# A change to a kernel

A Trainium2 kernel in raw Bass. Each change is traced through the code before it is run; then its result is given, and at the end why.

## The inputs

From the reference program:

~~~python
kernel_name = 'mk_macaron_d2_jaxref_r8_82a42d'
~~~

The reference program's inputs, by name, type and shape:

~~~text
L0_attn_x: float32 [8, 1024, 128]
L0_attn_Wq: float32 [128, 128]
L0_attn_Wk: float32 [128, 128]
L0_attn_Wv: float32 [128, 128]
L0_attn_Wo: float32 [128, 128]
L0_ffn_router_w: float32 [8, 128]
L0_ffn_lora_down: float32 [8, 16, 128]
L0_ffn_lora_up: float32 [8, 128, 16]
L1_attn_W_DQ: float32 [128, 32]
L1_attn_b_DQ: float32 [32]
L1_attn_W_UQ: float32 [32, 1024]
L1_attn_b_UQ: float32 [1024]
L1_attn_W_DKV: float32 [128, 32]
L1_attn_b_DKV: float32 [32]
L1_attn_W_UK: float32 [32, 1024]
L1_attn_b_UK: float32 [1024]
L1_attn_W_UV: float32 [32, 1024]
L1_attn_b_UV: float32 [1024]
L1_attn_W_QR: float32 [32, 256]
L1_attn_b_QR: float32 [256]
L1_attn_W_KR: float32 [128, 32]
L1_attn_b_KR: float32 [32]
L1_attn_W_O: float32 [1024, 128]
L1_attn_b_O: float32 [128]
L1_ffn_weight: float32 [128, 128]
L1_ffn_bias: float32 [128]
~~~

## The kernel

This version passes the check below. Parts that the changes do not touch are left out, as marked.

~~~python
import itertools
from contextlib import ExitStack
import numpy as np
import concourse.bass as bass
from concourse import mybir
F32 = mybir.dt.float32
F32R = mybir.dt.float32r
F16 = mybir.dt.float16
BF16 = mybir.dt.bfloat16
I32 = mybir.dt.int32
ALU = mybir.AluOpType
ACT = mybir.ActivationFunctionType
AX_X = mybir.AxisListType.X
P = 128
B, T, C = 8, 1024, 128
NT = T // P
HALF = T // 2
LN_EPS = 1e-5
E, R = 8, 16
W = 64
H0, D0 = 16, 8
NB = T // W
HB = NB // 2
REP = 4
QUADS = H0 // 4
G = H0 // 2
VP = 3
VW = VP * 2 * D0 + 1
P_GAIN = 2.0 ** 14
PADT = W + T
QB = 32
NQ = C // QB
NH, DK, DC, DR = 8, 128, 32, 32
KR = DC + DR
QR = 3 * DC
QUARTER = T // 4
SCALE1 = 1.0 / float(np.sqrt(DK + DR))
class Count:
    def __init__(self, sem):
        self.sem, self.n, self.value = sem, 0, {}
    def up(self, key):
        self.n += 1
        self.value[key] = self.n
        return self.sem, 1
    def at(self, key):
        return self.sem, self.value.get(key, 1)
class Rehearsal:
    def _none(self, *args, **kw):
        return self
# ... lines 50 to 52 left out
class Engine:
    def __init__(self, engine):
        self.engine, self.seen = engine, {}
    def wait_ge(self, sem, value):
        if self.seen.get(sem.name, 0) < value:
            self.seen[sem.name] = value
            self.engine.wait_ge(sem, value)
class TensorE(Engine):
    def __init__(self, engine):
        super().__init__(engine)
        self.matmul, self.transpose = engine.matmul, engine.transpose
class ScalarE(Engine):
    def __init__(self, engine):
        super().__init__(engine)
        self.activation = engine.activation
class VectorE(Engine):
    def __init__(self, engine):
        super().__init__(engine)
        self.tensor_copy, self.memset, self.reciprocal = engine.tensor_copy, engine.memset, engine.reciprocal
        self.tensor_tensor, self.tensor_scalar = engine.tensor_tensor, engine.tensor_scalar
        self.tensor_reduce, self.scalar_tensor_tensor = engine.tensor_reduce, engine.scalar_tensor_tensor
        self.bn_stats, self.bn_aggr = engine.bn_stats, engine.bn_aggr
class GpSimdE(Engine):
    def __init__(self, engine):
        super().__init__(engine)
        self.tensor_copy, self.memset = engine.tensor_copy, engine.memset
        self.tensor_tensor, self.tensor_scalar = engine.tensor_tensor, engine.tensor_scalar
STAGES = "awbcmd"
def last_norm(stage, b):
    if b >= 2:
        return stage, b - 2
    i = STAGES.index(stage)
    return (STAGES[i - 1], B - 2 + b) if i else None
def window_plan():
    PARTS = {"turn": 3, "once": 3, "q": 2, "k": 2, "v": 3, "out": 4}
    had = {}
    def start(item, j):
        before = had.get(j)
        had[j] = item
        return [item, j, before, 0]
    def part_of(run):
        run[3] += 1
        return tuple(run[:3]), run[3]
    def projections(hb):
        return ([("once", hb, w) for w in range(2)]
                + [(kind, hb, q) for q in range(QUADS) for kind in ("q", "k")]
                + [("v", hb, i) for i in range(2)])
# ... lines 100 to 103 left out
    units = 2 * B * NB
    waiting, outs, active, norm, steps = [], [], {}, None, []
    for i in range(units + 24):
        now = {"norm": None, "parts": []}
# ... lines 108 to 113 left out
        if norm:
            norm[1] += 1
            now["norm"] = tuple(norm)
            if norm[1] == 8:
                waiting.append(("turn", norm[0], 0))
                norm = None
        for j in (6, 7):
# ... lines 121 to 127 left out
        for j in (6, 7):
            if j not in active and (outs or waiting) and (i % 2 == j % 2 or len(active) == 0):
                active[j] = start((outs or waiting).pop(0), j)
                now["parts"].append(part_of(active[j]))
        if i % 2 == 1 and i >= 7 and (i - 7) // 2 < B * NB and (i - 7) // 2 % 4 == 3:
            outs.append(("out", (i - 7) // 8, 0))
        steps.append(now)
    assert not (waiting or outs or active)
    return opening, steps
ROW_LEAD = 11
PIPELINE = 13
Q_BUFS, P_BUFS = 3, 8
def low_rank_plan():
    U = B * NH
    PARTS = {"query": 3, "shift": 2, "o": 2, "turn": 2, "cq": 4, "key": 5, "const": 2, "value": 2,
             "back": 2, "proj": 2}
    had, banks = {}, itertools.cycle((6, 7))
    def begin(item):
        j = next(banks)
        before = had.get(j)
        had[j] = item
        return [item, j, before, 1]
    def prepare(b):
        return ([(kind, b, i) for kind in ("turn", "cq", "key") for i in range(2)]
                + [("const", b, 0), ("value", b, 0)])
    def regular(g):
        for kind, i, at in (("query", 0, -13), ("query", 1, -9), ("shift", 0, -6), ("shift", 1, -2), ("o", 0, 13)):
            u, rest = divmod(g - at, NT)
            if rest == 0 and 0 <= u < U:
                return kind, u, i
        return None
    opening = []
    for item in [("bias", 0, 0)] + prepare(0):
        if item[0] == "bias":
            opening.append(((item, None, None), 1))
            continue
        run = begin(item)
        for part in range(1, PARTS[item[0]] + 1):
            opening.append((tuple(run[:3]), part))
    steps, running, waiting = [], [], []
    g = -PIPELINE
    while g < NT * U + 10 or running or waiting:
        early, late = [], []
        b, r = divmod(g, NT * NH)
        if 0 <= b < B - 1:
            if r < 8:
                early.append(((("norm", b + 1, r + 1), None, None), 1))
            elif r == 8:
                early.append(((("bias", b + 1, 0), None, None), 1))
                waiting += prepare(b + 1)
        if r == 8 and 1 <= b <= B:
            waiting += [("back", b - 1, i) for i in range(4)] + [("proj", b - 1, i) for i in range(2)]
        for run in running:
            run[3] += 1
            early.append((tuple(run[:3]), run[3]))
        running = [run for run in running if run[3] < PARTS[run[0][0]]]
        item = regular(g)
        if item is None and waiting and (g % NT in (0, 1, 4) or g >= NT * U):
            item = waiting.pop(0)
        if item:
            run = begin(item)
            late.append((tuple(run[:3]), 1))
            running.append(run)
        steps.append((g, early, late))
        g += 1
    return opening, steps
def build_program(nc, x_in, w128, w_mla, w64, w33, w1, consts, spread_in, out):
    ctx = ExitStack()
    with ctx:
        def sb(name, shape, dt, where=ctx):
            return where.enter_context(nc.sbuf_tensor(name, shape, dt))
        def new_sem(name):
            return ctx.enter_context(nc.semaphore(name))
        counts = []
        def signal(name):
            counts.append(Count(new_sem(name)))
            return counts[-1]
        pair = [ctx.enter_context(nc.psum_tensor(f"pair{i}", [P, 1024], F32)) for i in range(4)]
        def bank(j):
            return pair[j // 2][:, (j % 2) * 512:(j % 2) * 512 + 512]
# ... lines 208 to 215 left out
        mv = sb("mv", [P, 2, NT, 2], F32)
        veps = sb("veps", [P, 2, NT], F32)
        rstd = sb("rstd", [P, 2, NT], F32)
        y = sb("y", [P, 2, NT, C], F32)
        mean_neg = sb("mean_neg", [P, 2, NT], F32)
# ... lines 221 to 236 left out
        neg_key, neg_query, neg_weight = (cst[:, o + 2 + E + i:o + 3 + E + i] for i in range(3))
        at = [0]
        def cut(n, src=Wt, rows=P):
            a = at[0]
            at[0] += n
            return src[0:rows, a:a + n]
# ... lines 243 to 249 left out
        b_keys = cut(1)
        w_ffn = cut(C)
        b_dq = Wt[0:QR, at[0]:at[0] + 1]
# ... lines 253 to 275 left out
        at[0] = 0
# ... lines 277 to 281 left out
        def quantised_tiles(label):
            with ExitStack() as own:
                step, ra, rc = (sb(f"{label}_{n}", [P, nb, QB], F32, own) for n in ("step", "even", "odd"))
                tq = sb(f"{label}_tq", [P, 2, nb, QB], F32, own)
                amax, rscale = (sb(f"{label}_{n}", [P, nb], F32, own) for n in ("amax", "rscale"))
                scale = sb(f"{label}_scale", [P, 2, nb], F32, own)
                xd = sb(f"{label}_xd", [P, 2, nb, QB], F32, own)
                xdT = sb(f"{label}_xdT", [P, 2, T], F32, own)
                return step, ra, rc, tq, amax, rscale, scale, xd, xdT
# ... lines 291 to 293 left out
        low = ExitStack()
        eye_r = sb("eye_r", [P, P], F32R, low)
        w_high = sb("w_high", [QR + 2, NH, KR + 1], F32R, low)
        w_query = sb("w_query", [QR + 2, NH, 2 * KR], F32R, low)
        w_const = sb("w_const", [QR + 2, NH], F32R, low)
        w_out = sb("w_out", [P, 2, C], F32, low)
        bo_row = sb("bo_row", [1, C], F32, low)
        bo_all = sb("bo_all", [P, C], F32, low)
        cq_raw = sb("cq_raw", [QR, HALF], F32, low)
        cq_hi = sb("cq_hi", [QR, HALF], F32R, low)
        cq = sb("cq", [QR + 2, 2, T], F32R, low)
        key_raw = sb("key_raw", [P, HALF], F32, low)
        key_hi = sb("key_hi", [P, HALF], F32R, low)
        key_hl = sb("key_hl", [P, 2, T], F32R, low)
        key_h1 = sb("key_h1", [KR + 2, 2, T], F32R, low)
        values = sb("values", [P, 2, NT, DC], F32, low)
        ones_col = sb("ones_col", [P, DC], F32, low)
        ccol = sb("ccol", [P, 2, NT, NH], F32, low)
        q_hi = sb("q_hi", [P, Q_BUFS, T], F32R, low)
        q_low = sb("q_low", [KR + 2, Q_BUFS, T], F32R, low)
        amax1 = sb("amax", [P, 2, 2, NT], F32, low)
        shift = sb("shift", [P, 2, 3, 4], F32, low)
        shift_cols = sb("shift_cols", [P, 2, 4, KR + 2], F32R, low)
        prob1 = sb("prob1", [P, P_BUFS, 1024], F32, low)
        oT1 = sb("oT1", [P, 2, HALF], F32, low)
        o_rsum = sb("o_rsum", [P, 2, 4, 2], F32, low)
        o_all = yT[:, 4:8, :].rearrange("p b c -> p (b c)")[:, 0:2 * NT * NH * DC].rearrange(
# ... lines 321 to 327 left out
        K_BANKS, PVB, ROW_BANKS, MISC = (0, 1, 2), 3, (4, 5), 6
        S_BANKS, T_BANKS, O_BANK = (0, 1, 2), (3, 4), 5
        O = bank(O_BANK)[:, 0:G * VW].rearrange("p (g v) -> p g v", g=G)
# ... lines 331 to 337 left out
        stats_done, mv_done, rstd_done = signal("norm_stats"), signal("norm_mv"), signal("norm_rstd")
        mean_done, centred = signal("norm_mean_negated"), signal("norm_centred_by_act")
        y_dve, y_act = signal("norm_y_by_dve"), signal("norm_y_by_act")
        x_dve, x_pool = signal("x_updated_by_dve"), signal("x_updated_by_pool")
        turned, featured = signal("features_turned"), signal("features_copied")
        def x_updated(stage, b):
            i = STAGES.index(stage)
            if i == 0:
                return x_landed[b]
            return x_dve.at((STAGES[i - 1], b))
        def y_ready(stage, b):
            return (y_act if stage in "cd" and b >= 2 else y_dve).at((stage, b))
        def norm_stats(e, stage, b, first, last):
            k = b % 2
            if first == 0:
                e.wait_ge(*x_updated(stage, b))
                if last_norm(stage, b):
                    e.wait_ge(*y_ready(*last_norm(stage, b)))
            for t in range(first, last):
                ins = e.bn_stats(stats[:, k, t, :], x[:, b * NT + t, :])
            if last == NT:
                ins.then_inc(*stats_done.up((stage, b)))
        def norm_aggregate(e, stage, b):
            k = b % 2
            e.wait_ge(*stats_done.at((stage, b)))
            for t in range(NT):
                ins = e.bn_aggr(mv[:, k, t, :], stats[:, k, t, :])
            ins.then_inc(*mv_done.up((stage, b)))
        def norm_begin_dve(e, stage, b):
            norm_stats(e, stage, b, 0, NT)
            norm_aggregate(e, stage, b)
        def y_free(stage, b):
            before = last_norm(stage, b)
            if before is None:
                return None
            if before[0] in "cd":
                return scaled.at(before)
            return turned.at((*before, 1))
        def norm_scale(e, stage, b, first, last):
            k = b % 2
            if first == 0:
                e.wait_ge(*rstd_done.at((stage, b)))
                if y_free(stage, b):
                    e.wait_ge(*y_free(stage, b))
            for t in range(first, last):
                ins = e.tensor_scalar(y[:, k, t, :], x[:, b * NT + t, :], mv[:, k, t, 0:1],
                                      rstd[:, k, t:t + 1], ALU.subtract, ALU.mult)
            if last == NT:
                ins.then_inc(*y_dve.up((stage, b)))
        def norm_pool(e, stage, b, negate=False):
            k = b % 2
            e.wait_ge(*mv_done.at((stage, b)))
            e.tensor_scalar(veps[:, k, :], mv[:, k, :, 1], LN_EPS, None, ALU.add).then_inc(*mean_done.up((stage, b, 0)))
            e.wait_ge(*mean_done.at((stage, b, 0)))
            e.tensor_tensor(rstd[:, k, :], veps[:, k, :], halfneg[:, :], ALU.pow).then_inc(*rstd_done.up((stage, b)))
            if negate:
                e.tensor_scalar(mean_neg[:, k, :], mv[:, k, :, 0], -1.0, None, ALU.mult).then_inc(
                    *mean_done.up((stage, b, 1)))
        def norm_act(e, stage, b):
            k = b % 2
            e.wait_ge(*mean_done.at((stage, b, 1)))
            e.wait_ge(*y_free(stage, b))
            for t in range(NT):
                e.activation(y[:, k, t, :], x[:, b * NT + t, :], ACT.Identity,
                             bias=mean_neg[:, k, t:t + 1]).then_inc(*centred.up((stage, b, t)))
            e.wait_ge(*rstd_done.at((stage, b)))
            for t in range(NT):
                e.wait_ge(*centred.at((stage, b, t)))
                ins = e.activation(y[:, k, t, :], y[:, k, t, :], ACT.Copy, scale=rstd[:, k, t:t + 1])
            ins.then_inc(*y_act.up((stage, b)))
        logits_done, gate_steps, exp_done = signal("gate_logits"), signal("gate_steps"), signal("gate_exp")
        spread_gates, up_done, mixed = signal("gates_spread"), signal("up_weights_gated"), signal("experts_mixed")
# ... lines 410 to 448 left out
        def act_gated(e, L):
            for b in range(B):
                for half in range(2):
                    j = 2 * (b % 2) + half
                    e.wait_ge(*turned.at((L, b, half)))
                    e.activation(yT[:, b, W + half * HALF:W + (half + 1) * HALF], bank(j), ACT.Copy).then_inc(
                        *featured.up((L, b, half)))
            e.wait_ge(*gate_steps.at((L, "d")))
            e.activation(gate_buf[:, 10, 3:4], gate_buf[:, 10, 2:3], ACT.Exp).then_inc(*exp_done.up(L))
        def pool_gated(e, L, n_early):
            for b in range(1 if L == "b" else 0, B):
                norm_pool(e, L, b)
            for b in range(n_early):
                norm_pool(e, {"a": "w", "b": "c"}[L], b)
        def dve_gated(e, L, n_early):
# ... lines 464 to 477 left out
            e.wait_ge(*gate_steps.at((L, "logit")))
            e.tensor_reduce(top[:, 0:1], logit, AX_X, ALU.max).then_inc(*gate_steps.up((L, "top")))
            e.wait_ge(*gate_steps.at((L, "top")))
            e.scalar_tensor_tensor(out=eq1, in0=logit, scalar=top[:, 0:1], in1=expert_rank,
                                   op0=ALU.is_equal, op1=ALU.mult).then_inc(*gate_steps.up((L, "eq1")))
            e.wait_ge(*gate_steps.at((L, "eq1")))
            e.tensor_reduce(wm1, eq1, AX_X, ALU.max).then_inc(*gate_steps.up((L, "wm1")))
# ... lines 485 to 547 left out
        def window_bank_free(e, before):
            if before is None:
                return
            kind, a, i = before
            if kind in ("once", "v"):
                e.wait_ge(*part_dve.at(before))
            elif kind == "out":
                e.wait_ge(*x_dve.at(("w out", a)))
            elif kind == "turn":
                e.wait_ge(*featured.at(("w", a, 1)))
            else:
                e.wait_ge(*part_act.at(before))
# ... lines 560 to 695 left out
        def window_queries_ready(e, hb):
            e.wait_ge(*(part_pool if hb else part_dve).at(("q", hb, QUADS - 1)))
# ... lines 698 to 847 left out
        def dve_scale(e, key, src, n_rows, amax, scale, rscale):
            e.tensor_reduce(amax, src, AX_X, ALU.max, apply_absolute_value=True).then_inc(*q_steps.up((key, "amax")))
            e.wait_ge(*q_steps.at((key, "amax")))
            e.tensor_scalar(scale, amax, 1.0 / 7.5, 1e-30, ALU.mult, ALU.max).then_inc(*q_steps.up((key, "scale")))
            e.wait_ge(*q_steps.at((key, "scale")))
            e.reciprocal(rscale, scale).then_inc(*q_steps.up((key, "recip")))
        def pool_scale(e, key, src, n_rows, rscale, tq):
            e.wait_ge(*q_steps.at((key, "recip")))
            e.tensor_tensor(tq, src, rscale.unsqueeze(2).broadcast_to([P, n_rows, QB]), ALU.mult).then_inc(
                *scaled.up(key))
# ... lines 858 to 874 left out
        def pool_dequantise(e, key, a, scale, dst, n_rows):
            e.wait_ge(*q_steps.at((key, "round")))
            e.tensor_tensor(dst, a, scale.unsqueeze(2).broadcast_to([P, n_rows, QB]), ALU.mult).then_inc(
                *dequant.up(key))
        def dve_quantised(e, L):
            step, ra, rc, tq, amax, rscale, scale, xd, xdT = quant[L]
            def scale_batch(b):
                k = b % 2
                e.wait_ge(*y_ready(L, b))
                if b:
                    e.wait_ge(*scaled.at((L, b - 1) if b > 1 or L == "d" else "w"))
                if b >= 2:
                    e.wait_ge(*dequant.at((L, b - 2)))
                dve_scale(e, (L, b), y[:, k].rearrange("p t (b k) -> p (t b) k", k=QB), nb, amax[:, :],
                          scale[:, k], rscale[:, :])
# ... lines 890 to 899 left out
            for b in range(B + 1):
# ... lines 901 to 911 left out
                if b:
                    e.wait_ge(*x_updated(L, b - 1))
                    for half in range(2):
# ... lines 915 to 918 left out
                        e.scalar_tensor_tensor(out=xs, in0=bank(j).rearrange("p (t c) -> p t c", c=C), scalar=0.5,
                                               in1=xs, op0=ALU.mult, op1=ALU.add).then_inc(
                            *x_dve.up((L, b - 1, half)))
                    x_dve.value[L, b - 1] = x_dve.n
        def pool_quantised(e, L):
            step, ra, rc, tq, amax, rscale, scale, xd, xdT = quant[L]
            def scale_batch(b):
                k = b % 2
                if b >= 2:
                    e.wait_ge(*q_steps.at(((L, b - 2), "round")))
                pool_scale(e, (L, b), y[:, k].rearrange("p t (b k) -> p (t b) k", k=QB), nb, rscale[:, :], tq[:, k])
# ... lines 930 to 944 left out
        def act_quantised(e, L):
# ... lines 946 to 949 left out
            for b in range(B):
# ... lines 951 to 955 left out
                for half in range(2):
                    e.wait_ge(*xd_turned.at((L, b, half)))
                    e.activation(xdT[:, k, half * HALF:(half + 1) * HALF], bank(2 * k + half), ACT.Copy).then_inc(
                        *xd_copied.up((L, b, half)))
        def pe_quantised(e, L):
# ... lines 961 to 990 left out
                                       stop=True, skip_group_check=True)
                    ins.then_inc(*products.up((L, b, half)))
        opening_m, plan_m = low_rank_plan()
        total = B * NH * NT
        set_low, mla_built = signal("low_rank_constants"), signal("low_rank_weights")
        mla_product = signal("low_rank_weight_products")
        cq_done, cq_raw_done, cq_hi_done = signal("cq_product"), signal("cq_raw"), signal("cq_high")
        cq_ready = signal("cq_ready")
        key_done, key_raw_done, key_hi_done = signal("key_product"), signal("key_raw"), signal("key_high")
        keys_done, const_done, const_ready = signal("keys_ready"), signal("query_constant"), signal("ccol_ready")
        value_done, value_ready, bias_added = signal("value_product"), signal("value_ready"), signal("x_bias_added")
        query_done, q_hi_done, q_lo_done = signal("query_product"), signal("query_high"), signal("query_low")
        row_scored, row_maxed, row_topped = signal("row_scores"), signal("row_half_maxima"), signal("row_maxima")
        shift_steps, shift_turned, shift_ready = signal("shift_steps"), signal("shift_turned"), signal("shift_rows")
        key_scored, key_exp, pv_done = signal("key_scores"), signal("key_exponentials"), signal("weighed_values")
# ... lines 1006 to 1009 left out
        def low_bank_free(e, before):
# ... lines 1011 to 1017 left out
                e.wait_ge(*shift_ready.at((a, i)))
            elif kind == "o":
                e.wait_ge(*o_ready.at(a))
            elif kind == "turn":
                e.wait_ge(*featured.at(("m", a, i)))
            elif kind == "cq":
                e.wait_ge(*cq_raw_done.at((a, i)))
            elif kind == "key":
                e.wait_ge(*key_raw_done.at((a, i)))
            elif kind == "const":
                e.wait_ge(*const_ready.at(a))
            elif kind == "value":
                e.wait_ge(*value_ready.at(a))
            elif kind == "back":
                e.wait_ge(*back_ready.at((a, i)))
            else:
                e.wait_ge(*x_dve.at(("m", a, i)))
        def pe_low_part(e, item, j, before, part):
# ... lines 1036 to 1040 left out
            if kind == "query":
                b, h = divmod(a, NH)
                e.wait_ge(*cq_ready.at((b, 1)))
                e.matmul(bank(j), w_query[:, h, :], cq[:, b % 2, sl], start=True, stop=True,
                         skip_group_check=True).then_inc(*query_done.up((a, i)))
            elif kind == "shift":
                e.wait_ge(*shift_steps.at((a, i, 4)))
# ... lines 1048 to 1074 left out
            elif kind == "cq":
                e.wait_ge(*featured.at(("m", a, 1)))
                e.matmul(bank(j)[0:QR, :], w_dq, yT[:, a % 2, W + i * HALF:W + (i + 1) * HALF], start=True, stop=True,
                         skip_group_check=True).then_inc(*cq_done.up((a, i)))
            elif kind == "key":
                e.matmul(bank(j), w_keys, yT[:, a % 2, W + i * HALF:W + (i + 1) * HALF], start=True, stop=True,
                         skip_group_check=True).then_inc(*key_done.up((a, i)))
            elif kind == "const":
                e.wait_ge(*cq_ready.at((a, 1)))
                for t in range(NT):
                    ins = e.matmul(bank(j)[:, t * NH:(t + 1) * NH], cq[:, a % 2, t * P:(t + 1) * P], w_const[:, :],
# ... lines 1086 to 1095 left out
        def queries_free(e, u):
            if u >= Q_BUFS:
                e.wait_ge(*key_scored.at((NT * (u - Q_BUFS) + NT - 1, 1)))
        def act_low_part(e, item, j, before, part):
            kind, a, i = item
            sl = slice(i * HALF, (i + 1) * HALF)
            if kind == "query" and part == 2:
                e.wait_ge(*query_done.at((a, i)))
                queries_free(e, a)
                e.activation(q_hi[:, a % Q_BUFS, sl], bank(j), ACT.Copy).then_inc(*q_hi_done.up((a, i)))
            elif kind == "shift" and part == 2:
                e.wait_ge(*shift_turned.at((a, i)))
                queries_free(e, a)
                e.activation(q_low[KR:KR + 2, a % Q_BUFS, sl], bank(j)[KR:KR + 2, :], ACT.Copy).then_inc(
                    *shift_ready.up((a, i)))
            elif kind == "turn" and part == 2:
                e.wait_ge(*turned.at(("m", a, i)))
                e.activation(yT[:, a % 2, W + i * HALF:W + (i + 1) * HALF], bank(j), ACT.Copy).then_inc(
                    *featured.up(("m", a, i)))
            elif kind == "cq" and part == 2:
                e.wait_ge(*cq_done.at((a, i)))
                if a or i:
                    e.wait_ge(*cq_ready.at((a, i - 1) if i else (a - 1, 1)))
                e.activation(cq_raw[:, :], bank(j)[0:QR, :], ACT.Identity, bias=b_dq).then_inc(
                    *cq_raw_done.up((a, i)))
            elif kind == "key" and part == 2:
                e.wait_ge(*key_done.at((a, i)))
                if a or i:
                    e.wait_ge(*keys_done.at((a, i - 1, 1) if i else (a - 1, 1, 1)))
                e.activation(key_raw[:, :], bank(j), ACT.Identity, bias=b_keys).then_inc(*key_raw_done.up((a, i)))
            elif kind == "back" and part == 2:
                e.wait_ge(*back_turned.at((a, i)))
                if a:
                    e.wait_ge(*projected.at((a - 1, 1)))
                e.activation(o_allT[:, 2 * i:2 * i + 2].rearrange("p t g q -> p (t g q)"), bank(j), ACT.Copy).then_inc(
                    *back_ready.up((a, i)))
        def dve_low_part(e, item, j, before, part):
            kind, a, i = item
            k = a % 2
            sl = slice(i * HALF, (i + 1) * HALF)
            if kind == "norm":
                if i in (1, 2):
                    norm_stats(e, "m", a, 4 * (i - 1), 4 * i)
                elif i == 3:
                    norm_aggregate(e, "m", a)
                elif i in (7, 8):
                    norm_scale(e, "m", a, 4 * (i - 7), 4 * (i - 6))
            elif kind == "query" and part == 3:
                e.wait_ge(*q_hi_done.at((a, i)))
                queries_free(e, a)
                e.tensor_tensor(q_low[0:KR, a % Q_BUFS, sl], bank(j)[0:KR, :], q_hi[0:KR, a % Q_BUFS, sl],
                                ALU.subtract).then_inc(*q_lo_done.up((a, i)))
            elif kind == "o" and part == 2:
                b, h = divmod(a, NH)
# ... lines 1150 to 1157 left out
                e.tensor_tensor(o_all[:, b % 2, :, h * DC:(h + 1) * DC].rearrange("p (q t) c -> p q t c", q=4),
                                turned_o[:, 0], o_rsum[:, k].unsqueeze(3).broadcast_to([P, 4, 2, DC]),
                                ALU.mult).then_inc(*o_ready.up(a))
            elif kind == "proj" and part == 2:
                xs = x[:, a * NT + 4 * i:a * NT + 4 * i + 4, :]
                e.wait_ge(*projected.at((a, i)))
                e.wait_ge(*bias_added.at(a))
                e.tensor_tensor(xs, bank(j).rearrange("p (t c) -> p t c", t=4), xs, ALU.add).then_inc(
                    *x_dve.up(("m", a, i)))
                x_dve.value["m", a] = x_dve.n
            elif kind == "cq" and part == 3:
                e.wait_ge(*cq_raw_done.at((a, i)))
                if a or i:
                    e.wait_ge(*cq_ready.at((a, i - 1) if i else (a - 1, 1)))
                e.tensor_copy(cq_hi[:, :], cq_raw[:, :]).then_inc(*cq_hi_done.up((a, i)))
            elif kind == "cq" and part == 4:
                e.wait_ge(*cq_hi_done.at((a, i)))
                if a >= 2:
                    e.wait_ge(*query_done.at((NH * (a - 1) - 1, 1)))
                e.scalar_tensor_tensor(out=cq[0:QR, k, sl], in0=cq_hi[:, :].bitcast(F32), scalar=neg_query[0:QR],
                                       in1=cq_raw[:, :], op0=ALU.mult, op1=ALU.add).then_inc(*cq_ready.up((a, i)))
            elif kind == "key" and part == 3:
                e.wait_ge(*key_raw_done.at((a, i)))
                if a or i:
                    e.wait_ge(*keys_done.at((a, i - 1, 1) if i else (a - 1, 1, 1)))
                e.tensor_copy(key_hi[:, :], key_raw[:, :]).then_inc(*key_hi_done.up((a, i)))
            elif kind == "key" and part == 4:
                e.wait_ge(*key_hi_done.at((a, i)))
                if a >= 2:
                    e.wait_ge(*key_scored.at((64 * (a - 1) - 1, 1)))
                e.scalar_tensor_tensor(out=key_hl[:, k, sl], in0=key_hi[:, :].bitcast(F32), scalar=neg_key,
                                       in1=key_raw[:, :], op0=ALU.mult, op1=ALU.add).then_inc(
                    *keys_done.up((a, i, 0)))
            elif kind == "key" and part == 5:
                e.tensor_copy(key_h1[0:KR, k, sl], key_raw[0:KR, :]).then_inc(*keys_done.up((a, i, 1)))
            elif kind == "const" and part == 2:
                e.wait_ge(*const_done.at(a))
                if a >= 2:
                    e.wait_ge(*shift_steps.at((NH * (a - 1) - 1, 1, 4)))
                e.tensor_copy(ccol[:, k], bank(j)[:, 0:NT * NH].rearrange("p (t h) -> p t h", t=NT)).then_inc(
                    *const_ready.up(a))
# ... lines 1199 to 1201 left out
                    e.wait_ge(*pv_done.at(2 * NH * (a - 1) - 1))
                e.tensor_copy(values[:, k, :, 0:DC], bank(j)[:, 0:NT * DC].rearrange("p (t c) -> p t c", t=NT)
                              ).then_inc(*value_ready.up(a))
        def pool_low_part(e, item, j, before, part):
            kind, a, i = item
            if kind == "norm" and i == 3:
                norm_pool(e, "m", a)
            elif kind == "bias":
                xs = x[:, a * NT:(a + 1) * NT, :]
                e.wait_ge(*y_ready("m", a))
                e.wait_ge(*mla_built.at("bo"))
                e.tensor_tensor(xs, xs, bo_all[:, :].unsqueeze(1).broadcast_to([P, NT, C]), ALU.add).then_inc(
                    *bias_added.up(a))
        def pe_row_scores(e, r, i):
            u, t = divmod(r, NT)
            b, k = u // NH, u % Q_BUFS
            e.wait_ge(*q_hi_done.at((u, t // 4)))
            if u % NH == t == 0:
                e.wait_ge(*keys_done.at((b, 1, 1)))
            if r:
                e.wait_ge(*row_maxed.at((r - 1, i)))
            e.matmul(bank(ROW_BANKS[i]), q_hi[:, k, t * P:(t + 1) * P], key_hl[:, b % 2, i * HALF:(i + 1) * HALF],
                     start=True, stop=True, skip_group_check=True).then_inc(*row_scored.up((r, i)))
        def dve_row_max(e, r, i):
            u, t = divmod(r, NT)
            e.wait_ge(*row_scored.at((r, i)))
            if u >= 2:
                e.wait_ge(*row_topped.at((u - 2, t // 4)))
            e.tensor_reduce(amax1[:, u % 2, i, t:t + 1], bank(ROW_BANKS[i]), AX_X, ALU.max).then_inc(
                *row_maxed.up((r, i)))
        def dve_row_top(e, u, i):
            ts4 = slice(4 * i, 4 * i + 4)
            e.wait_ge(*row_maxed.at((NT * u + 4 * i + 3, 1)))
            if u:
                e.wait_ge(*shift_steps.at((u - 1, i, 1)))
            e.tensor_tensor(shift[:, i, 0, :], amax1[:, u % 2, 0, ts4], amax1[:, u % 2, 1, ts4], ALU.max).then_inc(
                *row_topped.up((u, i)))
        def pool_shift(e, u, i):
            b, h = divmod(u, NH)
            ts4 = slice(4 * i, 4 * i + 4)
            top, mc, sk = (shift[:, i, n, :] for n in range(3))
            c = ccol[:, b % 2, ts4, h]
            e.wait_ge(*row_topped.at((u, i)))
            e.wait_ge(*const_ready.at(b))
            if u:
                e.wait_ge(*shift_steps.at((u - 1, i, 4)))
            e.tensor_tensor(mc, top, c, ALU.add).then_inc(*shift_steps.up((u, i, 1)))
            e.wait_ge(*shift_steps.at((u, i, 1)))
            e.tensor_tensor(sk, c, mc, ALU.subtract).then_inc(*shift_steps.up((u, i, 2)))
            e.wait_ge(*shift_steps.at((u, i, 2)))
            if u:
                e.wait_ge(*shift_turned.at((u - 1, i)))
            e.tensor_copy(shift_cols[:, i, :, KR], sk).then_inc(*shift_steps.up((u, i, 3)))
            e.wait_ge(*shift_steps.at((u, i, 3)))
            e.tensor_tensor(shift_cols[:, i, :, KR + 1], sk, shift_cols[:, i, :, KR], ALU.subtract).then_inc(
                *shift_steps.up((u, i, 4)))
        def pe_key_scores(e, g, half):
# ... lines 1259 to 1269 left out
            e.matmul(bank(j), key_h1[:, b % 2, ks], q_low[:, k, sl], start=False, stop=True,
                     skip_group_check=True).then_inc(*key_scored.up((g, half)))
        def act_exponentials(e, g):
            for half in range(2):
                e.wait_ge(*key_scored.at((g, half)))
                if half == 0 and g >= P_BUFS:
                    before = g - P_BUFS
                    e.wait_ge(*pv_done.at(before // 4))
                    if before % NT < NT - 1:
                        e.wait_ge(*summed_keys.at(max(before % NT, 1) + before // NT * NT))
                e.activation(prob1[:, g % P_BUFS, half * HALF:(half + 1) * HALF], bank(K_BANKS[(2 * g + half) % 3]),
                             ACT.Exp, scale=SCALE1).then_inc(*key_exp.up((g, half)))
        def pool_sum(e, g):
            u, t = divmod(g, NT)
            into, p = key_sum[u % 2], prob1[:, g % P_BUFS, :]
            e.wait_ge(*key_exp.at((g, 1)))
            if t == 1:
                if u >= 2:
                    e.wait_ge(*pv_done.at(2 * (u - 2) + 1))
                e.tensor_tensor(into, prob1[:, (g - 1) % P_BUFS, :], p, ALU.add).then_inc(*summed_keys.up(g))
            else:
                e.wait_ge(*summed_keys.at(g - 1))
                e.tensor_tensor(into, into, p, ALU.add).then_inc(*summed_keys.up(g))
        def pe_weigh(e, n):
            u = n // 2
# ... lines 1295 to 1314 left out
        def act_take_weighed(e, u):
            e.wait_ge(*pv_done.at(2 * u + 1))
            if u >= 2:
                e.wait_ge(*o_turned.at(u - 2))
            e.activation(oT1[:, u % 2, :], bank(PVB), ACT.Copy).then_inc(*o_copied.up(u))
# ... lines 1320 to 1350 left out
        def act_low_rank(e):
            for (item, j, before), part in opening_m:
                act_low_part(e, item, j, before, part)
            for g, early, late in plan_m:
                if (g - 12) % NT == 0 and 0 <= g - 12 < total:
                    act_take_weighed(e, (g - 12) // NT)
                for (item, j, before), part in early:
                    act_low_part(e, item, j, before, part)
                if 0 <= g < total:
                    act_exponentials(e, g)
# ... lines 1361 to 1420 left out
        def pe(e):
            e.wait_ge(*set_pool.at("pad"))
            pe_gated(e, "a")
            pe_window(e)
            pe_gated(e, "b")
            pe_quantised(e, "c")
            pe_low_rank(e)
            pe_quantised(e, "d")
        def dve(e):
            e.wait_ge(*const_landed)
            e.tensor_copy(eye_bf[:, :], eye)
            e.tensor_copy(mask_bf[:, 0, :], mask_any)
            e.tensor_copy(mask_bf[:, 1, :], mask_first).then_inc(*set_dve.up("mask"))
            dve_gated(e, "a", 1)
            dve_window(e)
            dve_gated(e, "b", 2)
            dve_quantised(e, "c")
            dve_low_rank(e)
            dve_quantised(e, "d")
        def act(e):
            act_gated(e, "a")
            act_window(e)
            act_gated(e, "b")
            act_quantised(e, "c")
            act_low_rank(e)
            act_quantised(e, "d")
        def pool(e):
            e.memset(halfneg[:, :], -0.5)
            e.memset(ones_row[:, :], 1.0)
            e.memset(yT[:, :, 0:W], 0.0).then_inc(*set_pool.up("pad"))
            e.wait_ge(*set_pool.at("pad"))
            pool_gated(e, "a", 1)
            pool_window(e)
            pool_gated(e, "b", 2)
            pool_quantised(e, "c")
            pool_low_rank(e)
            pool_quantised(e, "d")
# ... lines 1458 to 1481 left out
        def _(eng):
            sync(eng)
        @block.tensor
        def _(eng):
            pe(TensorE(eng))
        @block.vector
        def _(eng):
            dve(VectorE(eng))
        @block.scalar
        def _(eng):
            act(ScalarE(eng))
        @block.gpsimd
        def _(eng):
            pool(GpSimdE(eng))
def shape_constants():
    i, j = np.arange(P)[:, None] % W, np.arange(2 * W)[None, :]
    allowed = (j > i) & (j <= i + W)
    rows = np.arange(P)
    head = rows // (REP * D0)
    cols = [np.eye(P), np.where(allowed, 0.0, -1e30), np.where(allowed & (j >= W), 0.0, -1e30),
            (head % 2 == 0)[:, None], (head % 2 == 1)[:, None],
            np.tile(E - np.arange(E), (P, 1)),
            np.where(rows >= KR, -1.0, 0.0)[:, None],
            np.where(rows // DC == 1, -1.0, 0.0)[:, None],
            np.where((rows // DC == 2) | (rows == QR + 1), -1.0, 0.0)[:, None]]
    return np.concatenate([c.astype(np.float32) for c in cols], axis=1)
def spread_selections():
    feature = np.arange(C)[:, None, None, None]
    kind = np.arange(4)[None, :, None, None]
    quad = np.arange(QUADS)[None, None, :, None]
    row = np.arange(P)[None, None, None, :]
    head, product, d = row // (REP * D0), row // D0 % REP, row % D0
    part = np.where(kind < 2, product // 2, product % 2)
    take = (feature == (4 * quad + head) * D0 + d) & (part == kind % 2)
    return take.astype(np.float32).reshape(C, 4 * QUADS * P)
def kernel(**inputs):
# ... lines 1518 to 1520 left out
    def cat(*parts):
        return np.concatenate(parts, axis=-1)
    def by_head(m, n):
        return m.reshape(m.shape[0], NH, n).transpose(2, 1, 0)
# ... lines 1525 to 1532 left out
    b_keys = cat(w["L1_attn_b_DKV"], w["L1_attn_b_KR"])
    b_dq = np.concatenate([w["L1_attn_b_DQ"]] * 3 + [np.zeros(P - QR, np.float32)])
# ... lines 1535 to 1546 left out
    args = [nc.dram_tensor(k, v.shape, mybir.dt.from_np(v.dtype), kind="ExternalInput").ap()
            for k, v in arrays.items()]
    out = nc.dram_tensor("out_dram", (B, T, C), F32, kind="ExternalOutput").ap()
# ... lines 1550 to 1553 left out
~~~

## The check

Each version is built for the chip and then run in the instruction-level simulator with its race detector on. The run must end, and the outputs must be finite and agree with the reference within bounds. A version can fail by a data race, a semaphore race, a deadlock, NaN or inf, wrong values, a read of memory that it has not written, or a refusal by the build. The simulator fills memory that was never written with NaN and refuses most reads of bytes that still belong to an earlier tile.

## Change 1, to the kernel above

~~~diff
--- before.py
+++ after.py
@@ -139,7 +139,7 @@
 Q_BUFS, P_BUFS = 3, 8
 def low_rank_plan():
     U = B * NH
-    PARTS = {"query": 3, "shift": 2, "o": 2, "turn": 2, "cq": 4, "key": 5, "const": 2, "value": 2,
+    PARTS = {"query": 3, "shift": 2, "o": 2, "turn": 2, "cq": 3, "key": 3, "const": 2, "value": 2,
              "back": 2, "proj": 2}
     had, banks = {}, itertools.cycle((6, 7))
     def begin(item):
@@ -299,11 +299,7 @@
         w_out = sb("w_out", [P, 2, C], F32, low)
         bo_row = sb("bo_row", [1, C], F32, low)
         bo_all = sb("bo_all", [P, C], F32, low)
-        cq_raw = sb("cq_raw", [QR, HALF], F32, low)
-        cq_hi = sb("cq_hi", [QR, HALF], F32R, low)
         cq = sb("cq", [QR + 2, 2, T], F32R, low)
-        key_raw = sb("key_raw", [P, HALF], F32, low)
-        key_hi = sb("key_hi", [P, HALF], F32R, low)
         key_hl = sb("key_hl", [P, 2, T], F32R, low)
         key_h1 = sb("key_h1", [KR + 2, 2, T], F32R, low)
         values = sb("values", [P, 2, NT, DC], F32, low)
@@ -311,7 +307,7 @@
         ccol = sb("ccol", [P, 2, NT, NH], F32, low)
         q_hi = sb("q_hi", [P, Q_BUFS, T], F32R, low)
         q_low = sb("q_low", [KR + 2, Q_BUFS, T], F32R, low)
-        amax1 = sb("amax", [P, 2, 2, NT], F32, low)
+        amax1 = sb("amax", [P, 2, NT, 2], F32, low)
         shift = sb("shift", [P, 2, 3, 4], F32, low)
         shift_cols = sb("shift_cols", [P, 2, 4, KR + 2], F32R, low)
         prob1 = sb("prob1", [P, P_BUFS, 1024], F32, low)
@@ -346,7 +342,7 @@
                 return x_landed[b]
             return x_dve.at((STAGES[i - 1], b))
         def y_ready(stage, b):
-            return (y_act if stage in "cd" and b >= 2 else y_dve).at((stage, b))
+            return (y_act if stage in "cd" and b >= 2 or stage == "m" and b else y_dve).at((stage, b))
         def norm_stats(e, stage, b, first, last):
             k = b % 2
             if first == 0:
@@ -384,7 +380,7 @@
                                       rstd[:, k, t:t + 1], ALU.subtract, ALU.mult)
             if last == NT:
                 ins.then_inc(*y_dve.up((stage, b)))
-        def norm_pool(e, stage, b, negate=False):
+        def norm_pool(e, stage, b, negate=False, offset=False):
             k = b % 2
             e.wait_ge(*mv_done.at((stage, b)))
             e.tensor_scalar(veps[:, k, :], mv[:, k, :, 1], LN_EPS, None, ALU.add).then_inc(*mean_done.up((stage, b, 0)))
@@ -393,6 +389,23 @@
             if negate:
                 e.tensor_scalar(mean_neg[:, k, :], mv[:, k, :, 0], -1.0, None, ALU.mult).then_inc(
                     *mean_done.up((stage, b, 1)))
+            if offset:
+                e.tensor_scalar(mean_neg[:, k, :], mv[:, k, :, 0], -1.0, None, ALU.mult).then_inc(
+                    *mean_done.up((stage, b, 1)))
+                e.wait_ge(*mean_done.at((stage, b, 1)))
+                e.wait_ge(*rstd_done.at((stage, b)))
+                e.tensor_tensor(mean_neg[:, k, :], mean_neg[:, k, :], rstd[:, k, :], ALU.mult).then_inc(
+                    *mean_done.up((stage, b, 2)))
+        def norm_scale_act(e, stage, b, first, last):
+            k = b % 2
+            if first == 0:
+                e.wait_ge(*mean_done.at((stage, b, 2)))
+                e.wait_ge(*y_free(stage, b))
+            for t in range(first, last):
+                ins = e.activation(y[:, k, t, :], x[:, b * NT + t, :], ACT.Identity, bias=mean_neg[:, k, t:t + 1],
+                                   scale=rstd[:, k, t:t + 1])
+            if last == NT:
+                ins.then_inc(*y_act.up((stage, b)))
         def norm_act(e, stage, b):
             k = b % 2
             e.wait_ge(*mean_done.at((stage, b, 1)))
@@ -994,9 +1007,9 @@
         total = B * NH * NT
         set_low, mla_built = signal("low_rank_constants"), signal("low_rank_weights")
         mla_product = signal("low_rank_weight_products")
-        cq_done, cq_raw_done, cq_hi_done = signal("cq_product"), signal("cq_raw"), signal("cq_high")
-        cq_ready = signal("cq_ready")
-        key_done, key_raw_done, key_hi_done = signal("key_product"), signal("key_raw"), signal("key_high")
+        cq_done, cq_hi_done, cq_ready = signal("cq_product"), signal("cq_high"), signal("cq_ready")
+        key_done, key_hi_done = signal("key_product"), signal("key_high")
+        key_h1_done = signal("key_high_copy")
         keys_done, const_done, const_ready = signal("keys_ready"), signal("query_constant"), signal("ccol_ready")
         value_done, value_ready, bias_added = signal("value_product"), signal("value_ready"), signal("x_bias_added")
         query_done, q_hi_done, q_lo_done = signal("query_product"), signal("query_high"), signal("query_low")
@@ -1021,9 +1034,9 @@
             elif kind == "turn":
                 e.wait_ge(*featured.at(("m", a, i)))
             elif kind == "cq":
-                e.wait_ge(*cq_raw_done.at((a, i)))
+                e.wait_ge(*cq_ready.at((a, i)))
             elif kind == "key":
-                e.wait_ge(*key_raw_done.at((a, i)))
+                e.wait_ge(*keys_done.at((a, i)))
             elif kind == "const":
                 e.wait_ge(*const_ready.at(a))
             elif kind == "value":
@@ -1114,15 +1127,19 @@
                     *featured.up(("m", a, i)))
             elif kind == "cq" and part == 2:
                 e.wait_ge(*cq_done.at((a, i)))
-                if a or i:
-                    e.wait_ge(*cq_ready.at((a, i - 1) if i else (a - 1, 1)))
-                e.activation(cq_raw[:, :], bank(j)[0:QR, :], ACT.Identity, bias=b_dq).then_inc(
-                    *cq_raw_done.up((a, i)))
+                if a >= 2:
+                    e.wait_ge(*query_done.at((NH * (a - 1) - 1, 1)))
+                e.activation(cq[0:QR, a % 2, sl], bank(j)[0:QR, :], ACT.Identity, bias=b_dq).then_inc(
+                    *cq_hi_done.up((a, i)))
             elif kind == "key" and part == 2:
                 e.wait_ge(*key_done.at((a, i)))
-                if a or i:
-                    e.wait_ge(*keys_done.at((a, i - 1, 1) if i else (a - 1, 1, 1)))
-                e.activation(key_raw[:, :], bank(j), ACT.Identity, bias=b_keys).then_inc(*key_raw_done.up((a, i)))
+                if a >= 2:
+                    e.wait_ge(*key_scored.at((64 * (a - 1) - 1, 1)))
+                e.activation(key_hl[:, a % 2, sl], bank(j), ACT.Identity, bias=b_keys).then_inc(*key_hi_done.up((a, i)))
+                e.activation(key_h1[0:KR, a % 2, sl], bank(j)[0:KR, :], ACT.Identity, bias=b_keys[0:KR]).then_inc(
+                    *key_h1_done.up((a, i)))
+            elif kind == "norm" and i in (7, 8):
+                norm_scale_act(e, "m", a, 4 * (i - 7), 4 * (i - 6))
             elif kind == "back" and part == 2:
                 e.wait_ge(*back_turned.at((a, i)))
                 if a:
@@ -1138,8 +1155,6 @@
                     norm_stats(e, "m", a, 4 * (i - 1), 4 * i)
                 elif i == 3:
                     norm_aggregate(e, "m", a)
-                elif i in (7, 8):
-                    norm_scale(e, "m", a, 4 * (i - 7), 4 * (i - 6))
             elif kind == "query" and part == 3:
                 e.wait_ge(*q_hi_done.at((a, i)))
                 queries_free(e, a)
@@ -1166,30 +1181,17 @@
                     *x_dve.up(("m", a, i)))
                 x_dve.value["m", a] = x_dve.n
             elif kind == "cq" and part == 3:
-                e.wait_ge(*cq_raw_done.at((a, i)))
-                if a or i:
-                    e.wait_ge(*cq_ready.at((a, i - 1) if i else (a - 1, 1)))
-                e.tensor_copy(cq_hi[:, :], cq_raw[:, :]).then_inc(*cq_hi_done.up((a, i)))
-            elif kind == "cq" and part == 4:
+                rows = slice(DC, 2 * DC)
                 e.wait_ge(*cq_hi_done.at((a, i)))
-                if a >= 2:
-                    e.wait_ge(*query_done.at((NH * (a - 1) - 1, 1)))
-                e.scalar_tensor_tensor(out=cq[0:QR, k, sl], in0=cq_hi[:, :].bitcast(F32), scalar=neg_query[0:QR],
-                                       in1=cq_raw[:, :], op0=ALU.mult, op1=ALU.add).then_inc(*cq_ready.up((a, i)))
+                e.scalar_tensor_tensor(out=cq[rows, k, sl], in0=bank(j)[rows, :], scalar=b_dq[rows],
+                                       in1=cq[rows, k, sl].bitcast(F32), op0=ALU.add, op1=ALU.subtract).then_inc(
+                    *cq_ready.up((a, i)))
             elif kind == "key" and part == 3:
-                e.wait_ge(*key_raw_done.at((a, i)))
-                if a or i:
-                    e.wait_ge(*keys_done.at((a, i - 1, 1) if i else (a - 1, 1, 1)))
-                e.tensor_copy(key_hi[:, :], key_raw[:, :]).then_inc(*key_hi_done.up((a, i)))
-            elif kind == "key" and part == 4:
+                rows = slice(KR, P)
                 e.wait_ge(*key_hi_done.at((a, i)))
-                if a >= 2:
-                    e.wait_ge(*key_scored.at((64 * (a - 1) - 1, 1)))
-                e.scalar_tensor_tensor(out=key_hl[:, k, sl], in0=key_hi[:, :].bitcast(F32), scalar=neg_key,
-                                       in1=key_raw[:, :], op0=ALU.mult, op1=ALU.add).then_inc(
-                    *keys_done.up((a, i, 0)))
-            elif kind == "key" and part == 5:
-                e.tensor_copy(key_h1[0:KR, k, sl], key_raw[0:KR, :]).then_inc(*keys_done.up((a, i, 1)))
+                e.scalar_tensor_tensor(out=key_hl[rows, k, sl], in0=bank(j)[rows, :], scalar=b_keys[rows],
+                                       in1=key_hl[rows, k, sl].bitcast(F32), op0=ALU.add, op1=ALU.subtract).then_inc(
+                    *keys_done.up((a, i)))
             elif kind == "const" and part == 2:
                 e.wait_ge(*const_done.at(a))
                 if a >= 2:
@@ -1205,7 +1207,7 @@
         def pool_low_part(e, item, j, before, part):
             kind, a, i = item
             if kind == "norm" and i == 3:
-                norm_pool(e, "m", a)
+                norm_pool(e, "m", a, offset=True)
             elif kind == "bias":
                 xs = x[:, a * NT:(a + 1) * NT, :]
                 e.wait_ge(*y_ready("m", a))
@@ -1217,7 +1219,8 @@
             b, k = u // NH, u % Q_BUFS
             e.wait_ge(*q_hi_done.at((u, t // 4)))
             if u % NH == t == 0:
-                e.wait_ge(*keys_done.at((b, 1, 1)))
+                e.wait_ge(*keys_done.at((b, 1)))
+                e.wait_ge(*key_h1_done.at((b, 1)))
             if r:
                 e.wait_ge(*row_maxed.at((r - 1, i)))
             e.matmul(bank(ROW_BANKS[i]), q_hi[:, k, t * P:(t + 1) * P], key_hl[:, b % 2, i * HALF:(i + 1) * HALF],
@@ -1227,14 +1230,14 @@
             e.wait_ge(*row_scored.at((r, i)))
             if u >= 2:
                 e.wait_ge(*row_topped.at((u - 2, t // 4)))
-            e.tensor_reduce(amax1[:, u % 2, i, t:t + 1], bank(ROW_BANKS[i]), AX_X, ALU.max).then_inc(
+            e.tensor_reduce(amax1[:, u % 2, t, i:i + 1], bank(ROW_BANKS[i]), AX_X, ALU.max).then_inc(
                 *row_maxed.up((r, i)))
         def dve_row_top(e, u, i):
             ts4 = slice(4 * i, 4 * i + 4)
             e.wait_ge(*row_maxed.at((NT * u + 4 * i + 3, 1)))
             if u:
                 e.wait_ge(*shift_steps.at((u - 1, i, 1)))
-            e.tensor_tensor(shift[:, i, 0, :], amax1[:, u % 2, 0, ts4], amax1[:, u % 2, 1, ts4], ALU.max).then_inc(
+            e.tensor_reduce(shift[:, i, 0, :], amax1[:, u % 2, ts4, :], AX_X, ALU.max).then_inc(
                 *row_topped.up((u, i)))
         def pool_shift(e, u, i):
             b, h = divmod(u, NH)
~~~

### Trace

1. The diff in order, without judgement.
- `PARTS`: cq goes from 4 to 3, key from 5 to 3.
- Buffers `cq_raw`, `cq_hi`, `key_raw`, `key_hi` go. `amax1` becomes [P, 2, NT, 2].
- `y_ready`: stage m with b > 0 now uses `y_act`.
- `norm_pool(offset=True)` computes -mean·rstd in `mean_neg`. New `norm_scale_act` writes y on ACT.
- Semaphores: `cq_raw_done` and `key_raw_done` go; `key_h1_done` is new; `keys_done` keys become (a, i).
- `low_bank_free`: cq waits on `cq_ready`, key on `keys_done.at((a, i))`.
- ACT cq writes `cq`; ACT key writes `key_hl`, then `key_h1`; ACT does norm 7 and 8.
- DVE cq part 3 rewrites rows 32:64; DVE key part 3 rewrites rows 64:128.
- Pool passes `offset=True`. `pe_row_scores` waits on `keys_done` and `key_h1_done`. Row maxima use the new layout.

2. Are the signs preserved? `shape_constants` ends with the columns rows >= KR, rows // 32 == 1, rows // 32 == 2, which are `neg_key`, `neg_query`, `neg_weight` in that order. Previously cq rows 32:64 held raw minus rounded and the other rows held raw, rounded on the write. Now ACT writes round(bank + b_dq) everywhere, and DVE stores (bank + b_dq) - cq in 32:64. For keys the low part is 64:128, as `slice(KR, P)` has it. The values agree.

3. Operand legality. DVE's `in0` is the only tensor in PSUM, and `in1`, the scalar and the output start at partition 32 (cq) or 64 (key). The Trainium skill's VectorE text warns about two SBUF inputs in different quadrants; here they share one. `b_keys[0:KR]` and `b_dq[rows]` lie inside 128 and 96 rows. All legal.

4. cq ordering. ACT waits `cq_done.at((a, i))` and, for a = 2, `query_done.at((7, 1))`, the last query of batch 0. The const matmuls of batch 0 stand earlier on PE. DVE waits `cq_hi_done.at((a, i))`, then raises `cq_ready`. PE's next user of the bank waits `cq_ready`, which follows both ACT's and DVE's reads. This handover is complete.

5. Norm on ACT. For (m, 1): `y_free` gives `scaled.at(("c", 7))`; for (m, 2), `turned.at(("m", 0, 1))`. Pool waits `mean_done` 1 and `rstd_done` before the product, and ACT waits `mean_done` 2. Can Pool overwrite `mean_neg` slot k while ACT reads it for (m, b-2)? Pool waits `mv_done`, after `stats_done`, after `norm_stats` waited `y_ready(*last_norm(...))`, now `y_act` of (m, b-2). Ordered. Pool's bias add into x also waits `y_ready("m", a)`. Batch 0 does not come through the plan's norm items, and its key still picks `y_dve`; the lines that run it are left out. The PE turn lines are left out as well.

6. Row maxima. `amax1[:, u % 2, t, i:i + 1]` fills [4, 2] per group; the reduction over X of `amax1[:, u % 2, ts4, :]` gives [P, 4], the shape of `shift[:, i, 0, :]`. It waits `row_maxed.at((8u + 4i + 3, 1))`, DVE's own last write, and half 0 precedes that. Reuse at u + 2 waits `row_topped`. Same values.

7. Key ordering. ACT part 2 issues two instructions reading bank j: the first writes `key_hl` and raises `key_hi_done`, the second reads `bank(j)[0:KR, :]`, writes `key_h1` and raises `key_h1_done`. DVE waits only `key_hi_done`, so DVE may read partitions 64:128 while ACT reads 0:64 of the same bank. The Trainium skill's PSUM text says different quadrants of one bank may be accessed together and were measured clean; quadrants 2, 3 and 0, 1 are distinct. That pair is harmless.

8. Who waits before PE overwrites the bank? `low_bank_free` for a key predecessor now has `e.wait_ge(*keys_done.at((a, i)))`. `keys_done` comes from DVE, whose only wait is on `key_hi_done`, the first ACT instruction. Nothing there covers the second ACT read. The old `key_raw_done` marked the sole PSUM reader.

9. Is that read covered by something else? Opening, banks cycling 6, 7: turn0 6, turn1 7, cq0 6, cq1 7, key0 6, key1 7, const 6, value 7. const on bank 6 has before = ("key", 0, 0) and waits `keys_done` = 1, plus `cq_ready.at((0, 1))`, which DVE raises after cq1, before the keys. key1's matmul on PE waits for cq1's release of bank 7, which is also earlier. So no printed wait of PE before const follows `key_h1_done` for (0, 0). The const matmuls write `bank(j)[:, t * NH:(t + 1) * NH]` on all 128 partitions, columns 0 to 63, and so, on partitions 0 to 63, bytes that ACT's `bank(j)[0:KR, :]` reads.

10. The remaining uses. value on bank 7 waits `keys_done` for (0, 1); that implies `key_hi_done` = 2, hence ACT has got past (0, 0)'s copy, but not (0, 1)'s. The only wait on `key_h1_done` is in `pe_row_scores`, at the first row of a batch, after the opening's const. In the steady state a key begun at step g has its bank reused at g + 2; waits on later `key_exp` may cover that by ACT's FIFO, but `pe_key_scores` is partly left out. Batch 0 does not have that cover, since no exponentials come before the opening.

11. Could timing hide it? ACT's second copy and DVE's subtraction run from about the same moment over 512 columns, so the copy often ends first. No semaphore orders it before the matmul, however, and a detector of unordered accesses needs no actual overlap.

12. Other reads of `key_h1`: row scores wait `key_h1_done.at((b, 1))`, and key scores follow on PE. Overwriting for a >= 2 waits `key_scored`. No deadlock appears: the waits in ACT's changed branches refer to work of earlier parts or steps. The body of `low_bank_free` is partly left out, but its key branch is printed.

13. Forecast: the first fault should be a race on PSUM bank 6 between ACT's `key_h1` copy of key (0, 0) and the const matmuls, because the bank is released on DVE's `keys_done` alone. It exists on every schedule as a missing order. The remaining doubt is whether an unseen PE wait supplies it.

Verdict before the run: it fails with a data race (chance of passing: 22 in 100).

### Result

The version failed with a data race.

~~~text
PsumBankConflict: PSUM bank conflict (core 0): PE WRITE(pair3) and the earlier Activation READ(pair3) both use PSUM bank 6, partitions 0-31, and nothing orders them: the earlier instruction is Activation instruction #1673 and engine PE is only synchronized with Activation instructions through #1672.
Prior Instruction I-27582 : ACT Activation out=[dt.float32r@key_h1_set:[[2048, 64], [1, 512]]] in=[dt.float32@pair3_set:[[1024, 64], [1, 512]], dt.float32@Wt_set+872:[[1002, 64], [1, 1]], 1, 0] func=ActivationFunctionType.Identity  update:S[key_high_copy]++1
Current Instruction I-6746 :  PE Matmult wait:S[keys_ready]>=1 out=[dt.float32@pair3_set:[[1024, 128], [1, 8]]] in=[dt.float32r@w_const_set:[[8, 98], [1, 8]], dt.float32r@cq_set:[[2048, 98], [1, 128]]] start_tensor_calc=True stop_tensor_calc=True tile_size=(128, 128) tile_position=(0, 0) 
~~~

## Trying a fix

Steps 8 and 9 found it: PE's const matmul waits `keys_ready` >= 1 and writes bank 6 of `pair3`; Activation #1673 is the `key_h1` copy, unordered after #1672, the `key_hl` copy. The bank's release must also count `key_h1_done`; that branch covers bank 7 too.

~~~diff
--- before.py
+++ after.py
@@ -1038,4 +1038,5 @@
             elif kind == "key":
                 e.wait_ge(*keys_done.at((a, i)))
+                e.wait_ge(*key_h1_done.at((a, i)))
             elif kind == "const":
                 e.wait_ge(*const_ready.at(a))
~~~

PE now reuses a key bank only after DVE's subtraction and ACT's second copy have both completed, in every batch and on both banks. ACT issues that copy in part 2 without waiting for the bank's next user, so no cycle should arise. The wait adds no increment and no space. The remaining risk is a second fault in left-out lines, such as the PE turn choosing a semaphore for y after the norm moved to ACT. Chance of passing: 86 in 100.

The patched version passed the check.

The run confirms the added wait in `low_bank_free`; it was not run on a chip. The patch cures the fault: PE may write a key's bank only after all three of its reads, ACT's two and DVE's one. It gives up no part of the change, and no overlap that was safe. The `cq` branch needs no such wait, since ACT reads that bank once and DVE follows it. The doubt about the PE turn was a guess at left-out lines, and the pass settles it only for the simulator.

## Why change 1 failed

The rule is in the Trainium skill's PSUM page: guard PSUM by bank and quadrant. So the release must follow every read by another engine in the quadrants that the next user writes; the const matmuls write all four. Before the change a key's bank had one reader, the activation into `key_raw`, and `key_raw_done` marked it; DVE worked from SBUF.

On a chip the missing order is real: PE and ACT overlapping in one bank and quadrant raise `PSUM_COLLISION` and spoil reads. Whether timing makes them overlap is not run.

The trace in hindsight. The forecast was right, and steps 8 and 9 decided it; both hold, and the order of banks in the opening recounts as written. "The only wait on `key_h1_done` is in `pe_row_scores`" holds in the printed lines. Step 2 leaves `rows == QR + 1` out of the `neg_weight` column, which the changed lines do not use, and step 11's "often ends first" rests on no timing shown. Step 5 left batch 0's norm and the turn lines to code left out, and step 10 left the steady state to `pe_key_scores`. The failing result settles the doubt about an unseen PE wait before const: there is none. The patched version, with the same norm, cq and row-maximum changes, passed the check; that settles steps 4 to 6 in the simulator only.

To carry over. When a PSUM bank gains a read, on the same engine or another, check that the waits before the bank's next writer cover the last read of each engine in the quadrants written. Try every reuse, the first one included, where waits of the steady state may not help.
